# A change to a kernel

A Trainium2 kernel in raw Bass. Each change is traced through the code before it is run; then its result is given, and at the end why.

## The inputs

The reference program's inputs, by name, type and shape:

~~~text
L0_attn_x: float32 [8, 512, 128]
L0_attn_Wq: float32 [128, 128]
L0_attn_bq: float32 [128]
L0_attn_Wk: float32 [128, 128]
L0_attn_bk: float32 [128]
L0_attn_Wv: float32 [128, 128]
L0_attn_bv: float32 [128]
L0_attn_Wo: float32 [128, 128]
L0_attn_bo: float32 [128]
L0_attn_Wpk: float32 [128, 128]
L0_attn_bpk: float32 [128]
L0_attn_Wpq: float32 [128, 128]
L0_attn_bpq: float32 [128]
L0_attn_rel_emb: float32 [128, 128]
L0_ffn_W_r: float32 [128, 128]
L0_ffn_W_k: float32 [128, 128]
L0_ffn_W_v: float32 [128, 128]
L0_ffn_mu_r: float32 [128]
L0_ffn_mu_k: float32 [128]
L1_attn_Wq: float32 [128, 128]
L1_attn_Wk: float32 [128, 128]
L1_attn_Wv: float32 [128, 128]
L1_attn_u: float32 [16, 8]
L1_attn_v: float32 [16, 8]
L1_attn_Wo: float32 [128, 128]
L1_attn_bo: float32 [128]
L1_ffn_w1_w: float32 [512, 128]
L1_ffn_w1_s: float32 [512]
L1_ffn_w2_w: float32 [512, 128]
L1_ffn_w2_s: float32 [512]
L1_ffn_h1_w: float32 [512, 512]
L1_ffn_h1_s: float32 [512]
L1_ffn_h2_w: float32 [512, 512]
L1_ffn_h2_s: float32 [512]
L1_ffn_w3_w: float32 [128, 512]
L1_ffn_w3_s: float32 [128]
~~~

## The kernel

This version passes the check below. Parts that the changes do not touch are left out, as marked.

~~~python
from contextlib import ExitStack
import concourse.bass as bass
from concourse import mybir
F32 = mybir.dt.float32
BF16 = mybir.dt.bfloat16
U32 = mybir.dt.uint32
ALU = mybir.AluOpType
ACT = mybir.ActivationFunctionType
AX = mybir.AxisListType
B, T, C = 8, 512, 128
H = 16
DH = C // H
NT = T // 128
NHEAD = B * H
SPAN = 64
REL = 2 * SPAN
# ... lines 17 to 19 left out
Q_PART = [0, 0, 0, 1, 1, 2]
K_PART = [0, 1, 2, 0, 1, 0]
NTERM = len(Q_PART)
TERM_RUNS = [(0, 3, 0), (3, 2, 1), (5, 1, 2)]
SR = NTERM * DH
R0 = SR + 3
# ... lines 26 to 36 stand in the diff
WIN = 2 * REL
VC = DH + 1
VW = 32
BASE = 32
SCALE = {0: (3 * DH) ** -0.5, 1: DH ** -0.5}
def build(nc, t):
    top = ExitStack()
    with top:
# ... lines 45 to 49 left out
        def start_phase():
            with nc.Block() as block:
                @block.sync
                def _(sp):
                    for handle in sems.values():
                        sp.sem_inc(handle, BASE)
        def end_phase():
            with nc.Block() as block:
                @block.sync
                def _(sp):
# ... lines 60 to 62 left out
            sems.clear()
# ... lines 64 to 70 stand in the diff
        heads_out = dram("heads_out", [NHEAD, VW, T], F32)
        resid = dram("resid", [B, T, C], F32)
        inverse = dram("inverse", [NHEAD, T], F32)
        shear_a = dram("shear_a", [4, 128, PITCH_A], F32)
        shear_b = dram("shear_b", [4, T, PITCH_B], F32)
        def tables_phase():
            with ExitStack() as ctx:
                def sb(name, shape, dt=F32):
                    return ctx.enter_context(nc.sbuf_tensor(name, shape, dt))
# ... lines 80 to 93 left out
                bias = sb("bias", [C, 4])
# ... lines 95 to 193 left out
                with nc.Block() as block:
# ... lines 195 to 258 left out
                    def _(v):
# ... lines 260 to 263 left out
                        with v.Fori(0, B // 2) as i:
                            for p in range(2):
# ... lines 266 to 274 left out
                                v.tensor_tensor(left[p][:, :, :], full[p][:, :, :], part[p][:, 0, :, :], ALU.subtract).then_inc(p_rest, 1)
                                v.wait_ge(p_rest, BASE + b + 1)
                                v.tensor_copy(part[p][:, 1, :, :], left[p][:, :, :]).then_inc(p_mid, 1)
                                v.wait_ge(p_mid, BASE + b + 1)
# ... lines 279 to 284 stand in the diff
            vslots = unroll // GROUP
            with ExitStack() as ctx:
                def sb(name, shape, dt=F32):
                    return ctx.enter_context(nc.sbuf_tensor(f"a{layer}_{name}", shape, dt))
                def s(name):
                    return sem(f"a{layer}_{name}")
                rows = RF if rel else R1
                stks = sb("stks", [rows, unroll, 4, T], BF16)
                stk = [stks[:, i] for i in range(unroll)]
                vs = [sb(f"vs{i}", [128, GROUP * NT * VC + VW - VC]) for i in range(vslots)]
                prob = [sb(f"prob{i}", [128, NT, T]) for i in range(2)]
# ... lines 296 to 325 stand in the diff
                    def __init__(self, i, at):
                        self.i, self.slot = i + at // unroll, at % unroll
# ... lines 328 to 347 stand in the diff
                    q.sem_inc(held_off, 1)
                per_stk = 16 if rel else 64
                def head_load(sp, h):
                    j, b = h.slot, h.n // H
                    own = bass.ts(h.n % H, DH)
# ... lines 353 to 362 stand in the diff
                def consts_load(sp, h):
                    src = consts[bass.ds(h.n % H, GROUP), :, QHI, :].rearrange("h r t -> r h t")
                    sp.dma_start(stks[SR:R0, h.slot:h.slot + GROUP, QHI, :], src).then_inc(consts_in[h.slot // GROUP], 16)
# ... lines 366 to 368 left out
                def shear_a_read(sp, h):
                    hold(sp, a_written, 16 * (h.n + 1))
                    skew = bass.AP(shear_a.tensor, (h.slot % 4) * 128 * PITCH_A, [[PITCH_A + 1, 128], [1, T]])
                    sp.dma_start(sheared[h.slot % 4][:, :], skew).then_inc(sheared_in[h.slot % 4], 16)
                def shear_b_write(sp, h):
                    hold(sp, corr_copied, h.n + 1)
                    dst = shear_b[h.slot % 4].rearrange("(n p) c -> p n c", p=128)[:, :, REL:2 * REL]
                    sp.dma_start(dst, corr[h.slot % 2][:, :, :]).then_inc(b_written, 16)
# ... lines 377 to 383 stand in the diff
                    hold(sp, out_copied, g + 1)
                    sp.dma_start(heads_out[bass.ts(g, GROUP)], outs[:, :]).then_inc(out_written, 16)
                    if more:
                        sp.dma_start(vs[h.slot // GROUP][:, 0:GROUP * NT * VC], values[g + vslots]).then_inc(v_in[h.slot // GROUP], 16)
                def sync_step(sp, i, j, left, weighed=True):
# ... lines 389 to 398 stand in the diff
                        head_load(sp, Head(i, j + LOAD_AHEAD))
                    if rel and j % GROUP == 1 and left >= 10:
# ... lines 401 to 409 left out
                with nc.Block() as block:
                    @block.sync
                    def _(sp):
                        if rel:
                            sp.wait_ge(blank, BASE + 1)
                            head_load(sp, Head(0, 0))
                            sp.wait_ge(blank, BASE + 1 + unroll)
                            for g in range(unroll // GROUP):
                                tab_load(sp, Head(0, GROUP * g))
                            for g in range(unroll // GROUP):
# ... lines 420 to 436 stand in the diff
                                shear_a_read(sp, Head(0, j))
# ... lines 438 to 452 left out
                        group_store(sp, Head(loops, FIRST + last - GROUP), False)
# ... lines 454 to 477 stand in the diff
                            pe.wait_ge(exped, BASE + 4 * h.n + 4)
                        if rel and k == 1:
                            pe.wait_ge(corr_copied, BASE + made(h.n + CORR_AHEAD))
                        elif rel and k == 3:
                            pe.wait_ge(key_copied, BASE + made(h.n + KEY_AHEAD + 1))
# ... lines 483 to 502 left out
                    def correction(pe, h):
                        pe.wait_ge(sheared_in[h.slot % 4], BASE + 16 * (h.use(4) + 1))
                        for n in range(NT):
                            q = slice(128 * n, 128 * n + 128)
# ... lines 507 to 522 stand in the diff
                        if rel and left >= CORR_AHEAD:
                            pe.wait_ge(copied, BASE + 4 * own.n + 3)
# ... lines 525 to 532 stand in the diff
                                pe.wait_ge(consts_in[g], BASE + 16)
                            for j in range(KEY_AHEAD):
                                pe.wait_ge(key_copied, BASE + j)
                                key_side(pe, Head(0, j))
                                if j >= 2:
# ... lines 538 to 544 stand in the diff
                            tensor_step(pe, 0, j, NHEAD, weighed=False)
# ... lines 546 to 549 left out
                            tensor_step(pe, loops, FIRST + j, last - 1 - j)
# ... lines 551 to 580 stand in the diff
                        v.tensor_copy(keyside[h.slot % 2][:, :], key_bank[:, :]).then_inc(key_copied, 1)
                    @block.vector
                    def _(v):
                        if rel:
                            v.memset(stks[0:RF, 0, :, :], 0.0).then_inc(blank, 1)
                            v.memset(tabs[0:RF, :, :], 0.0).then_inc(blank, 1)
# ... lines 587 to 613 stand in the diff
                            vector_step(0, j, NHEAD)
# ... lines 615 to 619 left out
                    def exp_tile(act, h, n):
# ... lines 621 to 627 stand in the diff
                        act.wait_ge(turned, BASE + 4 * h.n + k + 1)
                        if k == 0:
                            act.wait_ge(pv_mm, BASE + 16 * (h.use(GROUP) - vslots + 1))
                        nc.scalar.copy(probt[h.slot][:, k, :], turned_bank[k][:, :]).then_inc(copied, 1)
# ... lines 632 to 635 left out
                    def corr_out(act, h):
                        act.wait_ge(corr_mm, BASE + h.n + 1)
                        act.wait_ge(b_written, BASE + 16 * (h.n - 1))
                        nc.scalar.copy(corr[h.slot % 2][:, :, :], corr_bank[:, :].rearrange("p (n r) -> p n r", n=NT)).then_inc(corr_copied, 1)
                    @block.scalar
                    def _(act):
# ... lines 642 to 654 stand in the diff
                            if rel and left >= CORR_AHEAD:
                                corr_out(act, Head(i, j + CORR_AHEAD))
# ... lines 657 to 664 left out
        def mixing_phase():
            with ExitStack() as ctx:
                def sb(name, shape, dt=F32):
                    return ctx.enter_context(nc.sbuf_tensor(f"m_{name}", shape, dt))
                def pair(name, shape, dt=F32):
                    return [sb(f"{name}{i}", shape, dt) for i in range(2)]
                def s(name):
                    return sem(f"m_{name}")
                ident, wo, bo = sb("ident", [128, 128]), sb("wo", [C, C]), sb("bo", [128, C])
                w_r, w_k, w_v = (sb(n, [C, C]) for n in ("w_r", "w_k", "w_v"))
                wq, wqs, wk, wv = (sb(n, [C, C]) for n in ("wq", "wqs", "wk", "wv"))
                mu, uv, uvs = sb("mu", [C, 2]), sb("uv", [C, 3]), sb("uvs", [C, 3])
                trig = sb("trig", [C, 4, T])
# ... lines 678 to 684 left out
                rstd, shift, half = sb("rstd", [128, 2, NT]), sb("shift", [128, 2, NT]), sb("half", [128, NT])
# ... lines 686 to 695 stand in the diff
                normed, biased, out_mm, summed1, summed2 = (s(n) for n in ("normed", "biased", "out_mm", "summed1", "summed2"))
# ... lines 697 to 700 left out
                q_mm, qs_mm, key_mm, v_mm = (s(n) for n in ("q_mm", "qs_mm", "key_mm", "v_mm"))
# ... lines 702 to 708 stand in the diff
                    return (b if 0 <= b < B else None for b in (i + 3, i + 2, i + 1, i))
                STEPS = range(-3, B)
                start_phase()
                with nc.Block() as block:
                    @block.sync
                    def _(sp):
# ... lines 715 to 730 left out
                        def write_values(b):
                            sp.wait_ge(v_out, BASE + b + 1)
                            sp.dma_start(values[bass.ts(b, H // GROUP)].rearrange("g p c -> p g c"),
                                         vt[b % 2][:, :, :, :].rearrange("p (g h) n c -> p g (h n c)", h=GROUP)).then_inc(v_written[b % 2], 16)
                        def write_stacks(b):
# ... lines 736 to 745 stand in the diff
                        load_sums(0, 1)
                        for dst, src in ((wo, t["WoT"]), (bo, t["bo"].partition_broadcast(128)), (ident, t["ident"])):
                            sp.dma_start(dst[:, :], src).then_inc(first_in, 16)
# ... lines 749 to 854 left out
                    def _(act):
# ... lines 856 to 866 left out
                        def queries_out(b):
# ... lines 868 to 881 stand in the diff
                            nc.scalar.copy(vt[b % 2][:, :, :, 0:DH].rearrange("p h n d -> p n h d"),
                                           v_bank[:, :].rearrange("p (n h d) -> p n h d", n=NT, d=DH)).then_inc(v_out, 1)
# ... lines 884 to 898 stand in the diff
                            act.wait_ge(summed2, BASE + b - 1)
                            act.wait_ge(flip1_mm, BASE + b - 1)
                            for n in range(NT):
                                last = nc.scalar.activation(x1[b % 2][:, n, :], pre1[:, n, :], ACT.Identity, bias=shift[:, 0, n:n + 1],
                                                            scale=rstd[:, 0, n:n + 1])
# ... lines 904 to 970 left out
                    def _(v):
# ... lines 972 to 1004 left out
                        def residual2(b):
# ... lines 1006 to 1008 left out
# ... lines 1009 to 1038 stand in the diff
                        invert(1, B)
# ... lines 1040 to 1068 left out
        def dense_phase(layer):
            first = layer == 0
            with ExitStack() as ctx:
                def sb(name, shape, dt=F32):
                    return ctx.enter_context(nc.sbuf_tensor(f"d{layer}_{name}", shape, dt))
                def s(name):
                    return sem(f"d{layer}_{name}")
# ... lines 1076 to 1090 left out
                    uvs = sb("uvs", [C, 3])
# ... lines 1092 to 1096 left out
                    full = sb("full", [C, 4, T])
                    qv = sb("qv", [C, 2, T])
                    rot = sb("rot", [C, 4, T])
                    left = sb("left", [C, 4, T])
                    part = sb("part", [C, 3, 4 * T + 2], BF16)
                    vt = sb("vt", [128, H, NT, VC])
# ... lines 1103 to 1169 left out
                with nc.Block() as block:
# ... lines 1171 to 1302 left out
                    def _(p):
                        p.memset(half[:, :], -0.5).then_inc(ready, 1)
                        p.wait_ge(ready, BASE + 1)
                        def step(b, more, load):
                            if more:
                                norm_pool(p, b + 1, 1)
                            if not first:
# ... lines 1310 to 1317 stand in the diff
                        if first:
# ... lines 1319 to 1321 left out
                    def _(act):
# ... lines 1323 to 1371 left out
                    def _(v):
# ... lines 1373 to 1411 left out
                            v.tensor_tensor(pre2[:, :, :], drop[:, :, :], x1[:, :, :], ALU.add).then_inc(e["added"], 1)
# ... lines 1413 to 1422 left out
                        def step0(b, more, load):
# ... lines 1424 to 1428 left out
                            for n in range(NT):
                                last = v.tensor_copy(vt[:, :, n, 0:DH],
# ... lines 1431 to 1438 stand in the diff
                            v.wait_ge(e["r1"], BASE + b + 1)
                            v.tensor_tensor(full[:, 2, :], rot[:, 0, :], rot[:, 1, :], ALU.add)
                            v.tensor_tensor(full[:, 3, :], rot[:, 2, :], rot[:, 3, :], ALU.add).then_inc(e["rot"], 1)
# ... lines 1442 to 1444 left out
                            flat = full[:, :, :].rearrange("p a t -> p (a t)")
                            lf = left[:, :, :].rearrange("p a t -> p (a t)")
                            v.tensor_tensor(lf, flat, part[:, 0, 0:4 * T], ALU.subtract).then_inc(e["left"], 1)
# ... lines 1448 to 1501 left out
    own = [np.concatenate([sin(p), sin(p)]) for p in (k, k + T)]
    swap = [np.concatenate([cos(p), -cos(p)]) for p in (k, k + T)]
    trig = np.stack([own[0], swap[0], own[1], swap[1]], 1)
    key = np.concatenate([cos(k), sin(k)]).astype(np.float32)
    bits = []
    left = key.copy()
    for _ in range(3):
# ... lines 1509 to 1511 left out
        left = left - (r << 16).astype(np.uint32).view(np.float32)
# ... lines 1513 to 1559 left out
~~~

## The check

Each version is built for the chip and then run in the instruction-level simulator with its race detector on. The run must end, and the outputs must be finite and agree with the reference within bounds. A version can fail by a data race, a semaphore race, a deadlock, NaN or inf, wrong values, a read of memory that it has not written, or a refusal by the build. The simulator fills memory that was never written with NaN and refuses most reads of bytes that still belong to an earlier tile.

## Change 1, to the kernel above

~~~diff
--- before.py
+++ after.py
@@ -26,11 +26,13 @@
 R1 = 2 * SR
 RF = 65
 KHI, KLO, QLO, QHI = range(4)
+KEY, EDGE, NEAR, FAR = range(4)
+ARRAYS = 5
 GROUP = 4
 NG = NHEAD // GROUP
 UNROLL = {0: 8, 1: 12}
 FIRST = GROUP
-SCORE_AHEAD, EXP_AHEAD = 6, 4
+SCORE_AHEAD, EXP_AHEAD = {0: 6, 1: 7}, {0: 4, 1: 5}
 CORR_AHEAD, KEY_AHEAD, LOAD_AHEAD = 4, 6, 7
 PITCH_A = SPAN + T + SPAN
 PITCH_B = 3 * REL
@@ -64,7 +66,7 @@
         bank = [top.enter_context(nc.psum_tensor(f"bank{i}", [128, 512], F32)) for i in range(8)]
         def dram(name, shape, dt):
             return nc.dram_tensor(name, shape, dt, kind="Internal").ap()
-        stack = {0: dram("stack0", [B, NTERM, C, 4, T], BF16), 1: dram("stack1", [B, NTERM, C, 4, T], BF16)}
+        stack = {0: dram("stack0", [B, NTERM, C, 4, T], BF16), 1: dram("stack1", [B, NTERM, C, ARRAYS, T], BF16)}
         consts = dram("consts", [H, R0 - SR, 4, T], BF16)
         values = dram("values", [NG, 128, GROUP * NT * VC], F32)
         table = dram("table", [H, R0, 2 * REL], BF16)
@@ -279,6 +281,7 @@
                                 v.tensor_tensor(part[p][:, 2, :, :], left[p][:, :, :], part[p][:, 1, :, :], ALU.subtract).then_inc(p_lo, 1)
         def attention_phase(layer):
             rel = layer == 0
+            score_ahead, exp_ahead = SCORE_AHEAD[layer], EXP_AHEAD[layer]
             unroll = UNROLL[layer]
             loops = (NHEAD - FIRST - LOAD_AHEAD) // unroll
             last = NHEAD - FIRST - unroll * loops
@@ -296,30 +299,35 @@
                 probt = [sb(f"probt{i}", [128, NT, T]) for i in range(unroll)]
                 negmax = [sb(f"negmax{i}", [128, NT]) for i in range(2)]
                 ident = sb("ident", [128, 128])
-                mask = sb("mask", [128, 128], U32)
                 outs = sb("outs", [128, T])
+                wide = WIN if rel else REL
+                corr = [sb(f"corr{i}", [128, NT, REL]) for i in range(2)]
+                band = [sb(f"band{i}", [128, NT, wide]) for i in range(2)]
+                if not rel:
+                    edges, signs = sb("edges", [R1, REL], BF16), sb("signs", [SR, 2])
+                    waves, back = sb("waves", [SR, T], BF16), sb("back", [SR, REL], BF16)
                 if rel:
+                    mask = sb("mask", [128, 128], U32)
                     tabs = sb("tabs", [RF, unroll, 2 * REL], BF16)
                     tab = [tabs[:, i] for i in range(unroll)]
                     keyside = [sb(f"keyside{i}", [128, T]) for i in range(2)]
                     sheared = [sb(f"sheared{i}", [128, T]) for i in range(4)]
-                    corr = [sb(f"corr{i}", [128, NT, REL]) for i in range(2)]
-                    band = [sb(f"band{i}", [128, NT, WIN]) for i in range(2)]
-                score_banks = bank[0:4] if rel else bank[0:3]
-                others = bank[4:5] if rel else bank[3:5]
+                score_banks = bank[0:4]
+                other = bank[4]
                 cbank = bank[7]
                 turned_bank = [bank[5], bank[6], bank[6], bank[5]] if rel else [bank[5], bank[6]] * 2
-                key_bank, corr_bank = bank[5], bank[6]
+                key_bank, corr_bank = bank[5], bank[6] if rel else bank[4]
                 s_const, s_pad, held_off, blank = s("const"), s("pad"), s("held_off"), s("blank")
                 stk_in = [s(f"stk_in{i}") for i in range(unroll)]
                 v_in = [s(f"v_in{i}") for i in range(vslots)]
-                score_mm, fixed, mid_fixed, added, maxed, exped = (s(n) for n in ("score_mm", "fixed", "mid_fixed", "added", "maxed", "exped"))
+                score_mm, fixed, added, maxed, exped = (s(n) for n in ("score_mm", "fixed", "added", "maxed", "exped"))
                 turned, copied, pv_mm, out_copied, out_written = (s(n) for n in ("turned", "copied", "pv_mm", "out_copied", "out_written"))
+                corr_mm, corr_copied, b_written = (s(n) for n in ("corr_mm", "corr_copied", "b_written"))
+                band_in = [s(f"band_in{i}") for i in range(2)]
+                edge_in, edges_set = s("edge_in"), s("edges_set")
                 if rel:
-                    key_mm, key_copied, a_written, corr_mm, corr_copied, b_written = (
-                        s(n) for n in ("key_mm", "key_copied", "a_written", "corr_mm", "corr_copied", "b_written"))
+                    key_mm, key_copied, a_written = (s(n) for n in ("key_mm", "key_copied", "a_written"))
                     sheared_in = [s(f"sheared_in{i}") for i in range(4)]
-                    band_in = [s(f"band_in{i}") for i in range(2)]
                     tab_in, consts_in = ([s(f"{n}_in{i}") for i in range(unroll // GROUP)] for n in ("tab", "consts"))
                 poskey_in = s("poskey_in")
                 class Head:
@@ -328,20 +336,17 @@
                         self.n = unroll * i + at
                     def use(self, ring):
                         return (unroll // ring) * self.i + self.slot // ring
-                def tile_banks(h, n):
-                    at = NT * h.slot + n
-                    return score_banks[at % len(score_banks)], others[at % len(others)]
+                def score_bank(h, n):
+                    return score_banks[(NT * h.slot + n) % len(score_banks)]
                 def made(n):
                     return min(n, NHEAD) if isinstance(n, int) else n
                 def cut(n):
-                    return min(T, 128 * n + (REL + SPAN if rel else 128))
+                    return min(T, 128 * n + (REL + SPAN if rel else 129))
                 def fix_cols(n):
-                    a = 128 * n + (SPAN if rel else 0)
+                    a = 128 * n + SPAN
                     return a, min(T, a + 128)
-                def mid_cols(n):
-                    return 128 * n + 1, min(T, 128 * n + 129)
                 def win_cols(n):
-                    a, e = 128 * n - SPAN, 128 * n - SPAN + WIN
+                    a, e = (128 * n - SPAN, 128 * n - SPAN + WIN) if rel else (128 * n + 1, 128 * n + 129)
                     return max(a, 0), min(e, T), max(a, 0) - a
                 def hold(q, event, value):
                     q.wait_ge(event, BASE + value)
@@ -353,10 +358,11 @@
                     if rel:
                         sp.dma_start(stk[j][0:SR, :, :], stack[0][b, :, own, :, :]).then_inc(stk_in[j], 16)
                     else:
-                        sp.dma_start(stk[j][0:SR, KLO:QLO + 1, :], stack[1][b, :, own, 0:2, :]).then_inc(stk_in[j], 16)
-                        sp.dma_start(stk[j][0:SR, KHI, :], stack[1][b, :, own, 0, :]).then_inc(stk_in[j], 16)
-                        sp.dma_start(stk[j][0:SR, QHI, :], stack[1][b, :, own, 1, :]).then_inc(stk_in[j], 16)
-                        sp.dma_start(stk[j][SR:R1, QLO:QHI + 1, :], stack[1][b, :, own, 2:4, :]).then_inc(stk_in[j], 16)
+                        sp.dma_start(stk[j][0:SR, KEY:NEAR + 1, :], stack[1][b, :, own, 0:3, :]).then_inc(stk_in[j], 16)
+                        sp.dma_start(stk[j][0:SR, FAR, :], stack[1][b, :, own, 2, :]).then_inc(stk_in[j], 16)
+                        flat = stack[1][b, :, own, :, :].rearrange("j c a t -> j c (a t)")
+                        sp.dma_start(stk[j][SR:R1, EDGE, :], flat[:, :, T + 1:2 * T + 1]).then_inc(stk_in[j], 16)
+                        sp.dma_start(stk[j][SR:R1, NEAR:FAR + 1, :], stack[1][b, :, own, 3:5, :]).then_inc(stk_in[j], 16)
                 def tab_load(sp, h):
                     src = table[bass.ds(h.n % H, GROUP)].rearrange("h r c -> r h c")
                     sp.dma_start(tabs[0:R0, h.slot:h.slot + GROUP, :], src).then_inc(tab_in[h.slot // GROUP], 16)
@@ -377,7 +383,7 @@
                 def shear_b_read(sp, h):
                     hold(sp, b_written, 16 * (h.n + 1))
                     skew = bass.AP(shear_b.tensor, (h.slot % 4) * T * PITCH_B + REL,
-                                   [[PITCH_B - 1, 128], [128 * PITCH_B, NT], [1, WIN]])
+                                   [[PITCH_B - 1, 128], [128 * PITCH_B, NT], [1, wide]])
                     sp.dma_start(band[h.slot % 2][:, :, :], skew).then_inc(band_in[h.slot % 2], 16)
                 def group_store(sp, h, more):
                     g = h.use(GROUP)
@@ -389,10 +395,10 @@
                     n = unroll * i + j
                     if rel and left > CORR_AHEAD:
                         shear_a_write(sp, Head(i, j + CORR_AHEAD + 1))
-                    if rel and left > 1:
+                    if left > 1:
                         hold(sp, added, 4 * (n + 1))
                         shear_b_read(sp, Head(i, j + 2))
-                    if rel and left > 2:
+                    if left > 2:
                         shear_b_write(sp, Head(i, j + 3))
                     if left > LOAD_AHEAD - 1:
                         hold(sp, maxed, 4 * n)
@@ -420,17 +426,26 @@
                                 own = slice(GROUP * g, GROUP * g + GROUP)
                                 sp.dma_start(stks[SR:R0, own, :, :].rearrange("r h a t -> r h (a t)"),
                                              consts[own].rearrange("h r a t -> r h (a t)")).then_inc(consts_in[g], 16)
+                        if not rel:
+                            sp.dma_start(waves[:, :], t["poskey"]).then_inc(edge_in, 16)
+                            sp.dma_start(signs[:, :], t["trig"][0:SR, 1, 0:2]).then_inc(edge_in, 16)
                         for g in range(vslots):
                             sp.dma_start(vs[g][:, 0:GROUP * NT * VC], values[g]).then_inc(v_in[g], 16)
                         sp.dma_start(ident[:, :], t["ident"]).then_inc(s_const, 16)
-                        sp.dma_start(mask[:, :], t[f"mask{layer}"]).then_inc(s_const, 16)
-                        if not rel:
-                            every = bass.AP(t["poskey"].tensor, 0, [[T, SR], [0, unroll], [1, T]])
-                            sp.dma_start(stks[SR:R1, :, KLO, :], every).then_inc(poskey_in, 16)
-                        if not rel:
-                            sp.wait_ge(blank, BASE + unroll)
+                        if rel:
+                            sp.dma_start(mask[:, :], t["mask0"]).then_inc(s_const, 16)
                         for j in range(1 if rel else 0, LOAD_AHEAD):
                             head_load(sp, Head(0, j))
+                        if not rel:
+                            sp.wait_ge(edges_set, BASE + 3)
+                            sp.dma_start(edges[SR:R1, :], back[:, :]).then_inc(edge_in, 16)
+                            every = bass.AP(t["poskey"].tensor, 0, [[T, SR], [0, unroll], [1, T]])
+                            sp.dma_start(stks[SR:R1, :, KEY, :], every).then_inc(poskey_in, 16)
+                            for j in range(2):
+                                shear_b_write(sp, Head(0, j))
+                            for j in range(2):
+                                shear_b_read(sp, Head(0, j))
+                            shear_b_write(sp, Head(0, 2))
                         if rel:
                             for j in range(2):
                                 shear_a_write(sp, Head(0, j))
@@ -454,24 +469,22 @@
                         sp.wait_ge(out_written, BASE + 16 * NG)
                     def score_tile(pe, h, n):
                         tile, k = 4 * h.n + n, stk[h.slot]
-                        score, other = tile_banks(h, n)
+                        score = score_bank(h, n)
                         q = slice(128 * n, 128 * n + 128)
                         c = cut(n)
+                        klo, khi, qlo, qhi = (KLO, KHI, QLO, QHI) if rel else (KEY, KEY, NEAR, FAR)
                         if n == 0:
                             pe.wait_ge(stk_in[h.slot], BASE + per_stk * (h.i + 1))
                             if rel:
                                 pe.wait_ge(consts_in[h.slot // GROUP], BASE + 16 * (h.i + 1))
                         pe.wait_ge(exped, BASE + tile - len(score_banks) + 1)
-                        pe.matmul(score[:, 0:c], k[:, QLO, q], k[:, KLO, 0:c], start=True, stop=True)
-                        khi = KHI if rel else KLO
+                        last = pe.matmul(score[:, 0:c], k[:, qlo, q], k[:, klo, 0:c], start=True, stop=True)
                         if c < T:
-                            pe.matmul(score[:, c:T], k[:, QHI, q], k[:, khi, c:T], start=True, stop=True)
-                        pe.wait_ge(fixed if rel else mid_fixed, BASE + tile - len(others) + 1)
-                        a, e = fix_cols(n)
-                        last = pe.matmul(other[:, 0:e - a], k[:, QHI, q], k[:, khi, a:e], start=True, stop=True)
-                        if not rel:
-                            a, e = mid_cols(n)
-                            last = pe.matmul(other[:, 128:128 + e - a], k[:, QLO, q], k[:, KHI, a:e], start=True, stop=True)
+                            last = pe.matmul(score[:, c:T], k[:, qhi, q], k[:, khi, c:T], start=True, stop=True)
+                        if rel:
+                            pe.wait_ge(fixed, BASE + tile)
+                            a, e = fix_cols(n)
+                            last = pe.matmul(other[:, 0:e - a], k[:, qhi, q], k[:, khi, a:e], start=True, stop=True)
                         last.then_inc(score_mm, 1)
                     def turn(pe, h, k):
                         if k == 0:
@@ -507,16 +520,25 @@
                             pe.matmul(corr_bank[:, q], sheared[h.slot % 4][:, q], ident[:, :], is_transpose=True, start=True, stop=False)
                             last = pe.matmul(corr_bank[:, q], stk[h.slot][:, QLO, q], tab[h.slot][:, REL:2 * REL], start=False, stop=True)
                         last.then_inc(corr_mm, 1)
+                    def edge(pe, h):
+                        pe.wait_ge(corr_copied, BASE + h.n)
+                        pe.wait_ge(stk_in[h.slot], BASE + per_stk * (h.i + 1))
+                        for n in range(NT):
+                            q = slice(128 * n, 128 * n + 128)
+                            last = pe.matmul(corr_bank[:, q], stk[h.slot][:, EDGE, q], edges[:, :], start=True, stop=True)
+                        last.then_inc(corr_mm, 1)
                     def ahead(i, j, k, tiles):
                         return Head(i, j + (k + tiles) // NT), (k + tiles) % NT
                     def tensor_step(pe, i, j, left, weighed=True):
                         own = Head(i, j)
                         for k in range(NT):
-                            if left >= (k + SCORE_AHEAD) // NT:
-                                score_tile(pe, *ahead(i, j, k, SCORE_AHEAD))
+                            if left >= (k + score_ahead) // NT:
+                                score_tile(pe, *ahead(i, j, k, score_ahead))
                             turn(pe, own, k)
                             if k == 0 and weighed:
                                 weigh(pe, Head(i, j - j % GROUP - GROUP), j % GROUP)
+                            if not rel and k == 1 and left >= CORR_AHEAD:
+                                edge(pe, Head(i, j + CORR_AHEAD))
                             if rel and k == 1 and left >= KEY_AHEAD:
                                 pe.wait_ge(copied, BASE + 4 * own.n + 1)
                                 key_side(pe, Head(i, j + KEY_AHEAD))
@@ -525,8 +547,11 @@
                             correction(pe, Head(i, j + CORR_AHEAD))
                     @block.tensor
                     def _(pe):
-                        pe.wait_ge(s_const, BASE + 32)
+                        pe.wait_ge(s_const, BASE + (32 if rel else 16))
                         if not rel:
+                            pe.wait_ge(edge_in, BASE + 48)
+                            for j in range(CORR_AHEAD):
+                                edge(pe, Head(0, j))
                             pe.wait_ge(poskey_in, BASE + 16)
                         if rel:
                             for g in range(unroll // GROUP):
@@ -538,7 +563,7 @@
                                     pe.wait_ge(corr_copied, BASE + j - 2)
                                     correction(pe, Head(0, j - 2))
                             pe.wait_ge(key_copied, BASE + KEY_AHEAD)
-                        for n in range(SCORE_AHEAD):
+                        for n in range(score_ahead):
                             score_tile(pe, *ahead(0, 0, 0, n))
                         pe.wait_ge(s_pad, BASE + vslots)
                         for j in range(FIRST):
@@ -551,30 +576,31 @@
                         for k in range(NT):
                             weigh(pe, Head(loops, FIRST + last - GROUP), k)
                     def mix(v, h, n):
-                        score, other = tile_banks(h, n)
+                        score = score_bank(h, n)
                         v.wait_ge(score_mm, BASE + 4 * h.n + n + 1)
                         a, e = fix_cols(n)
                         v.sem_inc(held_off, 1)
                         v.copy_predicated(score[:, a:e], mask[:, 0:e - a], other[:, 0:e - a]).then_inc(fixed, 1)
                     def finish(v, h, n):
-                        score, other = tile_banks(h, n)
-                        v.wait_ge(fixed, BASE + 4 * h.n + n + 1)
+                        score = score_bank(h, n)
+                        if n == 0:
+                            v.wait_ge(band_in[h.slot % 2], BASE + 16 * (h.use(2) + 1))
                         if rel:
-                            if n == 0:
-                                v.wait_ge(band_in[h.slot % 2], BASE + 16 * (h.use(2) + 1))
-                            a, e, w = win_cols(n)
-                            v.tensor_tensor(score[:, a:e], score[:, a:e], band[h.slot % 2][:, n, w:w + e - a], ALU.add).then_inc(added, 1)
+                            v.wait_ge(fixed, BASE + 4 * h.n + n + 1)
                         else:
-                            a, e = mid_cols(n)
-                            v.sem_inc(held_off, 1)
-                            v.copy_predicated(score[:, a:e], ident[:, 0:e - a].bitcast(U32),
-                                              other[:, 128:128 + e - a]).then_inc(mid_fixed, 1)
+                            v.wait_ge(score_mm, BASE + 4 * h.n + n + 1)
+                        a, e, w = win_cols(n)
+                        v.tensor_tensor(score[:, a:e], score[:, a:e], band[h.slot % 2][:, n, w:w + e - a], ALU.add).then_inc(added, 1)
                     def row_max(v, h, n):
-                        score, other = tile_banks(h, n)
-                        v.wait_ge(added if rel else mid_fixed, BASE + 4 * h.n + n + 1)
+                        score = score_bank(h, n)
+                        v.wait_ge(added, BASE + 4 * h.n + n + 1)
                         if n == 0:
                             v.wait_ge(exped, BASE + 4 * (h.n - 1))
                         v.tensor_reduce(negmax[h.slot % 2][:, n:n + 1], score[:, :], AX.X, ALU.max, negate=True).then_inc(maxed, 1)
+                    def edge_out(v, h):
+                        v.wait_ge(corr_mm, BASE + h.n + 1)
+                        v.wait_ge(b_written, BASE + 16 * (h.n - 1))
+                        v.tensor_copy(corr[h.slot % 2][:, :, :], corr_bank[:, :].rearrange("p (n r) -> p n r", n=NT)).then_inc(corr_copied, 1)
                     def key_out(v, h):
                         v.wait_ge(key_mm, BASE + h.n + 1)
                         v.wait_ge(a_written, BASE + 16 * (h.n - 1))
@@ -587,27 +613,40 @@
                             for j in range(1, unroll):
                                 v.memset(stks[0:RF, j, :, :], 0.0).then_inc(blank, 1)
                         else:
-                            for j in range(unroll):
-                                v.memset(stks[0:R1, j, KHI, :], 0.0).then_inc(blank, 1)
+                            v.memset(back[:, 0:1], 0.0).then_inc(edges_set, 1)
+                            v.wait_ge(edge_in, BASE + 32)
+                            v.tensor_copy(back[:, 1:REL], bass.AP(waves[:, :].tensor, T - 1, [[T, SR], [-1, REL - 1]])).then_inc(edges_set, 1)
+                            v.tensor_scalar(edges[0:SR, :], waves[:, 1:REL + 1], signs[:, 0:1], -1.0, ALU.mult, ALU.mult).then_inc(edges_set, 1)
                         for g in range(vslots):
                             v.memset(vs[g][:, GROUP * NT * VC:], 0.0).then_inc(s_pad, 1)
-                        v.wait_ge(s_const, BASE + 32)
                         if rel:
+                            v.wait_ge(s_const, BASE + 32)
                             for j in range(KEY_AHEAD):
                                 key_out(v, Head(0, j))
-                        for n in range(SCORE_AHEAD):
-                            mix(v, *ahead(0, 0, 0, n))
-                            if n:
+                        else:
+                            for j in range(CORR_AHEAD):
+                                edge_out(v, Head(0, j))
+                        for n in range(score_ahead):
+                            if rel:
+                                mix(v, *ahead(0, 0, 0, n))
+                            if rel and n:
                                 row_max(v, *ahead(0, 0, 0, n - 1))
                             finish(v, *ahead(0, 0, 0, n))
+                            if not rel and n:
+                                row_max(v, *ahead(0, 0, 0, n - 1))
                         def vector_step(i, j, left):
                             for k in range(NT):
-                                if left >= (k + SCORE_AHEAD) // NT:
-                                    mix(v, *ahead(i, j, k, SCORE_AHEAD))
-                                if left >= (k + SCORE_AHEAD - 1) // NT:
-                                    row_max(v, *ahead(i, j, k, SCORE_AHEAD - 1))
-                                if left >= (k + SCORE_AHEAD) // NT:
-                                    finish(v, *ahead(i, j, k, SCORE_AHEAD))
+                                if left >= (k + score_ahead) // NT:
+                                    if rel:
+                                        mix(v, *ahead(i, j, k, score_ahead))
+                                    else:
+                                        finish(v, *ahead(i, j, k, score_ahead))
+                                if left >= (k + score_ahead - 1) // NT:
+                                    row_max(v, *ahead(i, j, k, score_ahead - 1))
+                                if rel and left >= (k + score_ahead) // NT:
+                                    finish(v, *ahead(i, j, k, score_ahead))
+                                if not rel and k == 3 and left >= CORR_AHEAD:
+                                    edge_out(v, Head(i, j + CORR_AHEAD))
                                 if rel and k == 1 and left >= KEY_AHEAD:
                                     key_out(v, Head(i, j + KEY_AHEAD))
                         for j in range(FIRST):
@@ -621,7 +660,7 @@
                         act.wait_ge(maxed, BASE + 4 * h.n + n + 1)
                         if n == 0:
                             act.wait_ge(turned, BASE + 4 * (h.n - 1))
-                        score, _ = tile_banks(h, n)
+                        score = score_bank(h, n)
                         nc.scalar.activation(prob[h.slot % 2][:, n, :], score[:, :], ACT.Exp,
                                              bias=negmax[h.slot % 2][:, n:n + 1]).then_inc(exped, 1)
                     def copy_turned(act, h, k):
@@ -642,13 +681,13 @@
                         if rel:
                             for j in range(CORR_AHEAD):
                                 corr_out(act, Head(0, j))
-                        for n in range(EXP_AHEAD):
+                        for n in range(exp_ahead):
                             exp_tile(act, *ahead(0, 0, 0, n))
                         def scalar_step(i, j, left, weighed=True):
                             own = Head(i, j)
                             for k in range(NT):
-                                if left >= (k + EXP_AHEAD) // NT:
-                                    exp_tile(act, *ahead(i, j, k, EXP_AHEAD))
+                                if left >= (k + exp_ahead) // NT:
+                                    exp_tile(act, *ahead(i, j, k, exp_ahead))
                                 copy_turned(act, own, k)
                                 if k == 1 and weighed and j % GROUP == GROUP - 1:
                                     group_out(act, Head(i, j - j % GROUP - GROUP))
@@ -686,10 +725,12 @@
                 veps, minus = sb("veps", [128, 2, NT]), sb("minus", [128, 2, NT])
                 xt1, xt2 = sb("xt1", [C, 1 + T]), sb("xt2", [C, T])
                 kr, kact, gate = sb("kr", [C, T]), sb("kact", [C, T]), sb("gate", [128, NT, C])
-                qv, rot = sb("qv", [C, 2, T]), sb("rot", [C, 4, T])
-                full, part = pair("full", [C, 4 * T]), pair("part", [C, 3, 4 * T + 2], BF16)
-                left, vt = sb("left", [C, 4 * T]), pair("vt", [128, H, NT, VC])
-                HALF = 2 * T
+                qv, rot = sb("qv", [C, T]), sb("rot", [C, 4, T])
+                WIDE = 5 * T + 2
+                QV, KEYS, QU, ROT0, ROT1 = 0, T + 2, 2 * T + 2, 3 * T + 2, 4 * T + 2
+                full, part = pair("full", [C, WIDE]), pair("part", [C, 3, WIDE + 2], BF16)
+                left, vt = sb("left", [C, WIDE]), pair("vt", [128, H, NT, VC])
+                HALVES = slice(0, ROT0), slice(ROT0, WIDE)
                 first_in, mix_in, const_in, sum_in, inv_out = (s(n) for n in ("first_in", "mix_in", "const_in", "sum_in", "inv_out"))
                 inverted, uvs_set, blank, weighted, half_set = (s(n) for n in ("inverted", "uvs_set", "blank", "weighted", "half_set"))
                 head_in, scale_in, x_in = ([s(f"{n}{i}") for i in range(2)] for n in ("head_in", "scale_in", "x_in"))
@@ -702,7 +743,7 @@
                 q_out, qs_out, key_out, v_out = (s(n) for n in ("q_out", "qs_out", "key_out", "v_out"))
                 spun, rotated, hi_set, rest, mid_set, lo_set = (s(n) for n in ("spun", "rotated", "hi_set", "rest", "mid_set", "lo_set"))
                 stored, v_written, stack_written = ([s(f"{n}{i}") for i in range(2)] for n in ("stored", "v_written", "stack_written"))
-                N_STACK = 4 * len(TERM_RUNS)
+                N_STACK = ARRAYS * len(TERM_RUNS)
                 q_bank, qs_bank, k_bank, v_bank, ffn_k_bank, flip2_bank, out_bank, flip1_bank = bank
                 gate_bank, kv_bank = v_bank, flip1_bank
                 def stages(i):
@@ -736,10 +777,12 @@
                             sp.wait_ge(lo_set, BASE + 2 * b + 2)
                             for first_term, n, q in TERM_RUNS:
                                 dst = stack[1][b, first_term:first_term + n].rearrange("j c a t -> c j a t")
-                                sp.dma_start(dst[:, :, 0, :], part[b % 2][:, 0:n, 0:T]).then_inc(stack_written[b % 2], 16)
-                                for a, at in ((1, T), (2, 2 * T), (3, 3 * T + 1)):
-                                    same = bass.AP(part[b % 2][:, :, :].tensor, q * (4 * T + 2) + at, [[3 * (4 * T + 2), C], [0, n], [1, T]])
-                                    sp.dma_start(dst[:, :, a, :], same).then_inc(stack_written[b % 2], 16)
+                                sp.dma_start(dst[:, :, 0, :], part[b % 2][:, 0:n, KEYS:KEYS + T]).then_inc(stack_written[b % 2], 16)
+                                for a, at, step in ((1, QV, QU - QV), (3, ROT0, ROT1 + 1 - ROT0)):
+                                    for k in range(2):
+                                        same = bass.AP(part[b % 2][:, :, :].tensor, q * (WIDE + 2) + at + k * step,
+                                                       [[3 * (WIDE + 2), C], [0, n], [1, T]])
+                                        sp.dma_start(dst[:, :, a + k, :], same).then_inc(stack_written[b % 2], 16)
                         def store_rows(b):
                             sp.wait_ge(row2, BASE + b + 1)
                             sp.dma_start(resid[b].rearrange("(n p) c -> p n c", p=128), x2[b % 2][:, :, :]).then_inc(stored[b % 2], 16)
@@ -868,14 +911,15 @@
                             act.wait_ge(q_mm, BASE + b + 1)
                             act.wait_ge(spun, BASE + b)
                             act.wait_ge(rest, BASE + 2 * b - 2)
-                            nc.scalar.activation(qv[:, 0, :], q_bank[:, :], ACT.Identity, bias=uvs[:, 1:2], scale=SCALE[1])
-                            nc.scalar.activation(full[b % 2][:, T:2 * T], q_bank[:, :], ACT.Identity, bias=uvs[:, 0:1],
+                            nc.scalar.activation(qv[:, :], q_bank[:, :], ACT.Identity, bias=uvs[:, 1:2], scale=SCALE[1])
+                            nc.scalar.activation(full[b % 2][:, QU:QU + T], q_bank[:, :], ACT.Identity, bias=uvs[:, 0:1],
                                                  scale=SCALE[1]).then_inc(q_out, 1)
                             act.wait_ge(qs_mm, BASE + b + 1)
-                            nc.scalar.activation(qv[:, 1, :], qs_bank[:, :], ACT.Identity, bias=uvs[:, 2:3], scale=SCALE[1]).then_inc(qs_out, 1)
+                            nc.scalar.activation(full[b % 2][:, QV:QV + T], qs_bank[:, :], ACT.Identity, bias=uvs[:, 2:3],
+                                                 scale=SCALE[1]).then_inc(qs_out, 1)
                         def keys_out(b):
                             act.wait_ge(key_mm, BASE + b + 1)
-                            nc.scalar.copy(full[b % 2][:, 0:T], k_bank[:, :]).then_inc(key_out, 1)
+                            nc.scalar.copy(full[b % 2][:, KEYS:KEYS + T], k_bank[:, :]).then_inc(key_out, 1)
                         def values_out(b):
                             act.wait_ge(v_mm, BASE + b + 1)
                             act.wait_ge(v_written[b % 2], BASE + 16 * (b // 2))
@@ -884,15 +928,16 @@
                         def high(b, h):
                             if h == 0:
                                 act.wait_ge(q_out, BASE + b + 1)
+                                act.wait_ge(qs_out, BASE + b + 1)
                                 act.wait_ge(key_out, BASE + b + 1)
                                 act.wait_ge(stack_written[b % 2], BASE + 16 * N_STACK * (b // 2))
                             else:
                                 act.wait_ge(rotated, BASE + 2 * b + 2)
-                            own = slice(HALF * h, HALF * h + HALF)
+                            own = HALVES[h]
                             nc.scalar.copy(part[b % 2][:, 0, own], full[b % 2][:, own]).then_inc(hi_set, 1)
                         def middle(b, h):
                             act.wait_ge(rest, BASE + 2 * b + h + 1)
-                            own = slice(HALF * h, HALF * h + HALF)
+                            own = HALVES[h]
                             nc.scalar.copy(part[b % 2][:, 1, own], left[:, own]).then_inc(mid_set, 1)
                         def rows1(b):
                             act.wait_ge(shift1, BASE + b + 1)
@@ -1009,30 +1054,31 @@
                             v.tensor_tensor(pre2[:, :, :], drop[:, :, :], x1[b % 2][:, :, :], ALU.add).then_inc(summed2, 1)
                         def spin(b):
                             v.wait_ge(q_out, BASE + b + 1)
-                            v.tensor_tensor(rot[:, 0, :], qv[:, 0, :], trig[:, 0, :], ALU.mult)
-                            v.tensor_tensor(rot[:, 2, :], qv[:, 0, :], trig[:, 2, :], ALU.mult)
+                            v.tensor_tensor(rot[:, 0, :], qv[:, :], trig[:, 0, :], ALU.mult)
+                            v.tensor_tensor(rot[:, 2, :], qv[:, :], trig[:, 2, :], ALU.mult)
                             v.wait_ge(qs_out, BASE + b + 1)
-                            v.tensor_tensor(rot[:, 1, :], qv[:, 1, :], trig[:, 1, :], ALU.mult)
-                            v.tensor_tensor(rot[:, 3, :], qv[:, 1, :], trig[:, 3, :], ALU.mult).then_inc(spun, 1)
+                            v.tensor_tensor(rot[:, 1, :], full[b % 2][:, QV:QV + T], trig[:, 1, :], ALU.mult)
+                            v.tensor_tensor(rot[:, 3, :], full[b % 2][:, QV:QV + T], trig[:, 3, :], ALU.mult).then_inc(spun, 1)
                         def rotate(b):
                             v.wait_ge(spun, BASE + b + 1)
-                            v.tensor_tensor(full[b % 2][:, 2 * T:3 * T], rot[:, 0, :], rot[:, 1, :], ALU.add).then_inc(rotated, 1)
-                            v.tensor_tensor(full[b % 2][:, 3 * T:4 * T], rot[:, 2, :], rot[:, 3, :], ALU.add).then_inc(rotated, 1)
+                            v.tensor_tensor(full[b % 2][:, ROT0:ROT0 + T], rot[:, 0, :], rot[:, 1, :], ALU.add).then_inc(rotated, 1)
+                            v.tensor_tensor(full[b % 2][:, ROT1:ROT1 + T], rot[:, 2, :], rot[:, 3, :], ALU.add).then_inc(rotated, 1)
                         def remainder(b, h):
                             v.wait_ge(hi_set, BASE + 2 * b + h + 1)
                             v.wait_ge(lo_set, BASE + 2 * b)
-                            own = slice(HALF * h, HALF * h + HALF)
+                            own = HALVES[h]
                             v.tensor_tensor(left[:, own], full[b % 2][:, own], part[b % 2][:, 0, own], ALU.subtract).then_inc(rest, 1)
                         def low(b, h):
                             v.wait_ge(mid_set, BASE + 2 * b + h + 1)
-                            own = slice(HALF * h, HALF * h + HALF)
+                            own = HALVES[h]
                             v.tensor_tensor(part[b % 2][:, 2, own], left[:, own], part[b % 2][:, 1, own], ALU.subtract).then_inc(lo_set, 1)
                         v.memset(xt1[:, 0:1], 0.0).then_inc(blank, 1)
                         for i in range(2):
                             v.memset(vt[i][:, :, :, DH:VC], 1.0).then_inc(blank, 1)
+                            v.memset(full[i][:, T:T + 2], 0.0).then_inc(blank, 1)
                             for j in range(3):
-                                v.memset(part[i][:, j, 4 * T:4 * T + 2], 0.0).then_inc(blank, 1)
-                        v.wait_ge(blank, BASE + 9)
+                                v.memset(part[i][:, j, WIDE:WIDE + 2], 0.0).then_inc(blank, 1)
+                        v.wait_ge(blank, BASE + 11)
                         invert(0, 1)
                         v.wait_ge(first_in, BASE + 48)
                         normalise(0)
@@ -1310,8 +1356,8 @@
                                 norm_pool(p, b, 2)
                             else:
                                 p.wait_ge(e["qk"], BASE + b + 1)
-                                p.tensor_tensor(rot[:, 1, :], qv[:, 1, :], trig[:, 1, :], ALU.mult)
-                                p.tensor_tensor(rot[:, 3, :], qv[:, 1, :], trig[:, 3, :], ALU.mult).then_inc(e["r1"], 1)
+                                p.tensor_tensor(rot[:, 1, :], full[b % 2][:, QV:QV + T], trig[:, 1, :], ALU.mult)
+                                p.tensor_tensor(rot[:, 3, :], full[b % 2][:, QV:QV + T], trig[:, 3, :], ALU.mult).then_inc(e["r1"], 1)
                                 if more:
                                     norm_pool(p, b + 1, 2)
                         norm_pool(p, 0, 1)
@@ -1431,8 +1477,8 @@
                                                      v_bank[:, n * 128:(n + 1) * 128].rearrange("p (h d) -> p h d", d=DH))
                             last.then_inc(e["vt"], 1)
                             v.wait_ge(e["qk"], BASE + b + 1)
-                            v.tensor_tensor(rot[:, 0, :], qv[:, 0, :], trig[:, 0, :], ALU.mult)
-                            v.tensor_tensor(rot[:, 2, :], qv[:, 0, :], trig[:, 2, :], ALU.mult).then_inc(e["r2"], 1)
+                            v.tensor_tensor(rot[:, 0, :], qv[:, :], trig[:, 0, :], ALU.mult)
+                            v.tensor_tensor(rot[:, 2, :], qv[:, :], trig[:, 2, :], ALU.mult).then_inc(e["r2"], 1)
                             if more:
                                 rows(v, b + 1, pre1, x1n, 1)
                             v.wait_ge(e["r2"], BASE + b + 1)
~~~

### Trace

1. The hunks in order.
 - Constants: KEY/EDGE/NEAR/FAR, ARRAYS = 5, and the ahead counts per layer (7 and 5 for layer 1).
 - `stack1` takes five arrays.
 - Attention allocations: corr, band, edges, signs, waves and back for layer 1. Score banks 0-3, `other` bank 4, layer 1 `corr_bank` bank 4. `mid_fixed` goes; `b_written`, `band_in`, `edge_in`, `edges_set` and the corr semaphores are allocated for both layers.
 - Helpers: `cut`, `win_cols`, `score_bank`.
 - `head_load`: new layer 1 layout.
 - `shear_b_read` width and `sync_step` guards.
 - SP prologue for layer 1.
 - PE `score_tile`, `edge` and prologue.
 - DVE `finish`, `edge_out` and prologue; ACT ahead counts.
 - Mixing: full, part and left become WIDE, QV moves into `full`, N_STACK = 15, memsets.
 - Dense: `qv[:, :]` and `full[b % 2][:, QV:QV + T]`.

2. Dense. `QV` is local to `mixing_phase`, and here `full` is `[C, 4, T]`, so these lines would fail if executed. They stand under `else` of `if not first` and in `step0`, the first-layer branch. `mixing_phase` already writes `stack[1]`, `values` and `resid` with `SCALE[1]`, which is the work of that branch. The calls are left out; the printed lines point to `dense_phase(1)` alone, where these names are never evaluated.

3. Mixing layout, T = 512. QV 0:512, gap 512:514, KEYS 514:1026, QU 1026:1538, ROT0 1538:2050, ROT1 2050:2562 = WIDE. The shifted ROT1 read is 2051:2563, and column 2562 is in the zeroed `part[..., WIDE:WIDE + 2]`. Blank count: 1 + 2*(1 + 1 + 3) = 11, equal to the wait. DMAs per term run: 1 + 2*2 = 5, times 3 runs = 15 = N_STACK. ACT's read of the gap follows DVE's memset through normalise and `q_mm`.

4. Does QV in `full` get overwritten too early? `queries_out(b)` waits `spun` ≥ b and `rest` ≥ 2b-2, so `spin(b-2)` and both remainders of b-2 are over. `high(b, 0)` now waits `qs_out`. Spin reads QV after `qs_out`. Closed.

5. Layer 1 arithmetic. With `own = [sin, sin]` and `swap = [cos, -cos]`, the near score is the swapped query dotted with [cos d, sin d], d = i-j. For d = -(r+1) the sine half flips; `signs` is trig index 1 at position 0, which is [1, -1]. So `edges[0:SR, r]` = -near at offset r+1. `back[:, r]` = waves[T-r], the far score of query i+1, and `back[:, 0]` = 0 leaves content only at j = i+1. The band maps w-p = r = j-i-1 at column 128n+1+w, matching `win_cols`. The row beyond the last query (QU's first column) only feeds corr row 511, whose r is always negative in range. The band covers shear columns 1 to 255; columns 1 to 127 are pad that layer 0's read also covered and no printed line writes.

6. Loads. Four DMAs give `per_stk` 64. The 0:SR rows get KEY, EDGE, NEAR, FAR; the SR:R1 rows get EDGE, NEAR, FAR by head and KEY once from `poskey`. All 96 rows are written before use. `edge_in`: 32 for waves and signs, and the third DMA only after `edges_set` 3, which follows DVE's wait on 32; PE waits 48. Closed.

7. PSUM. The conditional in `key_bank, corr_bank = bank[5], bank[6] if rel else bank[4]` binds to the second item. Layer 1 uses 0-3 scores, 4 corr, 5-6 turned, 7 cbank. `edge` waits `corr_copied` ≥ h.n, so DVE has left bank 4. Score tile t waits `exped` ≥ t-3; finish, row_max and exp follow through `added` and `maxed`. No bank is shared by two live uses. Matmul c = 129, 257, 385, 512; at n = 3 `last` is the first matmul.

8. Deadlock? PE step t asks score t+7, needing tile t+3 exped; ACT did t+4 at step t-1. ACT's tile 8 at step 3 needs turned 4, and PE turn 3 does not wait on it. Edge(own+4) needs `corr_copied` own+4, done by DVE at step own-1, k = 3. SP step n needs `added` 4(n+1), and DVE needs band n+2 only at own n, k = 1. No cycle. The exact place of `group_store` is left out.

9. SBUF for layer 1 grows by about 10 KB: stks 48, probt 96, prob 16, all others under 20, so well under 208 KB. Mixing grows by about 10 KB and its total cannot be formed.

10. Ring of `b_written`, steady state. `sync_step` n does `shear_b_read(n+2)`, which holds `b_written` ≥ 16(n+3), before `shear_b_write(n+3)`. Only one write is ever in flight, so each multiple of 16 names one write. The shear_b slot of head n-1 is free since `added` ≥ 4(n+1). Tail guards `left > 1` and `left > 2` agree.

11. Does the prologue keep that property? It runs `for j in range(2): shear_b_write(sp, Head(0, j))`, then the two reads. Write 0 holds `corr_copied` ≥ 1, write 1 holds ≥ 2; neither holds `b_written`. `edge_out(1)` waits `b_written` ≥ 0, so it does not wait for write 0. Both writes can be in flight on one semaphore. Then `shear_b_read(0)` holds ≥ 16, and DVE's `edge_out(2)`, which overwrites `corr[0]`, waits ≥ 16.

12. Can write 1 satisfy that 16? The Trainium skill's DMA page says completion is not FIFO per issuing engine and that two DMAs in flight sharing a semaphore let a wait for the first pass on the second's increments. So 16 may come from write 1, or from parts of both, while write 0's data has not landed. For layer 0's shear_a, the printed `shear_a_write(sp, Head(0, j))` and `shear_a_read(sp, Head(0, j))` sit in the same loop body, so write 1 there is issued after write 0's 16. The new loops split that alternation. Write 2 is safe: read 1 holds 32 before it. The layer 0 shear_b prologue is left out and cannot be compared.

13. Weighing. The arithmetic, stack counts, banks and progress all close. The open fault is the layer 1 prologue: waits on `b_written` ≥ 16 that either of two unordered DMA increments can meet. It is met before any score is finished. A simulator that keeps one queue's completions in order would let it through, so some chance of passing remains; the forecast is a semaphore race.

Verdict before the run: it fails with a semaphore race (chance of passing: 36 in 100).

### Result

The version failed with a semaphore race.

~~~text
SemaphoreRace: SP (I-6852) waits for semaphore $102 a1_b_written >= 48, which can be met by SP (I-6847) (incremented it to 48) and also by SP (I-6850) (incremented it to 64): on hardware the wait may pass after either.
~~~

## Trying a fix

Steps 11 and 12 found it. With `BASE` = 32, the wait for 48 is `shear_b_read(sp, Head(0, 0))`; I-6847 is write 0 and I-6850 is write 1, raising `a1_b_written` to 48 and 64. Write 1 has to be issued only after that wait.

~~~diff
--- before.py
+++ after.py
@@ -444,5 +444,4 @@
                             for j in range(2):
                                 shear_b_write(sp, Head(0, j))
-                            for j in range(2):
                                 shear_b_read(sp, Head(0, j))
                             shear_b_write(sp, Head(0, 2))
~~~

Read 0 now waits for 48 before write 1 is issued, and read 1 waits for 64 before write 2, so each count names one write. This also covers the waits in `edge_out(2)` and `edge_out(3)`. Neither read needs a later write, so no deadlock appears and no count changes. What remains is a fault in layer 1's arithmetic or in left-out lines that the early stop hid; passing is likelier than not. Chance of passing: 82 in 100.

The patched version passed the check.

The pass confirms the cause and the cure: each write's full count is now awaited before the next write is issued, though the patched version was not run on a chip. It gives up the overlap of the first two `shear_b` writes. A semaphore per slot, as `band_in` has, with each wait recounted, would be another mend; it was not run.

## Why change 1 failed

The Trainium skill's DMA page gives the rule: completion is not FIFO per issuing engine, and increments of two DMAs in flight on one semaphore can fill the first one's wait early. Before the change, layer 1 had no `shear_b` traffic, so it had no such waits to protect. On a chip, `band` for head 0 could be read from `shear_b` bytes not yet landed. That harm is not run for this kernel.

The trace in hindsight. The forecast was right. Steps 11 and 12 decided it, and both hold.

Step 11's other exposed wait, `edge_out` for head 2 at 16, is not in the message. The patched version removes it too, since write 1 now follows write 0's full count.

Step 2's call site, step 3's ordering of the gap memset, step 5's pad in `shear_b` and step 8's `group_store` rested partly on left-out lines. The patched version keeps all of these, as well as the layouts, counts and banks, so its pass settles the trace's doubts about them for this check.

To carry over. When a prologue of DMA writes and reads on one shared semaphore is regrouped into separate loops, count how many writes are in flight at each wait. An intermediate multiple of 16 names the first write only if the next write's increments are ordered after that wait, or after the full count of the first write, for instance by another wait on that count before the next write is issued.
